# A change to a kernel

A Trainium2 kernel in raw Bass. Each change is traced through the code before it is run; then its result is given, and at the end why.

## The inputs

From the reference program:

~~~python
kernel_name = 'mk_xattn_seq_d2_seqx_r8_9d7c83'
~~~

The reference program's inputs, by name, type and shape:

~~~text
x: float32 [32, 64, 128]
ctx_768: float32 [32, 64, 96]
L0_xattn_Wq1: float32 [128, 1024]
L0_xattn_Wk1: float32 [128, 1024]
L0_xattn_Wv1: float32 [128, 1024]
L0_xattn_Wo1: float32 [1024, 128]
L0_xattn_bo1: float32 [128]
L0_xattn_Wq2: float32 [128, 1024]
L0_xattn_Wk2: float32 [96, 1024]
L0_xattn_Wv2: float32 [96, 1024]
L0_xattn_Wo2: float32 [1024, 128]
L0_xattn_bo2: float32 [128]
L0_xattn_Wp: float32 [128, 1024]
L0_xattn_bp: float32 [1024]
L0_xattn_Wf: float32 [512, 128]
L0_xattn_bf: float32 [128]
L0_xattn_g1: float32 [128]
L0_xattn_b1: float32 [128]
L0_xattn_g2: float32 [128]
L0_xattn_b2: float32 [128]
L0_xattn_g3: float32 [128]
L0_xattn_b3: float32 [128]
L1_xattn_Wq: float32 [128, 128]
L1_xattn_bq: float32 [128]
L1_xattn_Wk: float32 [96, 128]
L1_xattn_bk: float32 [128]
L1_xattn_Wv: float32 [96, 128]
L1_xattn_bv: float32 [128]
L1_xattn_Wo: float32 [128, 128]
L1_xattn_bo: float32 [128]
L1_xattn_ln_g: float32 [128]
L1_xattn_ln_b: float32 [128]
L1_xattn_W1: float32 [128, 512]
L1_xattn_b1: float32 [512]
L1_xattn_W2: float32 [512, 128]
L1_xattn_b2: float32 [128]
~~~

## The kernel

This version passes the check below. Parts that the changes do not touch are left out, as marked.

~~~python
import concourse.bass as bass
from concourse import mybir
from contextlib import ExitStack
F32 = mybir.dt.float32
F32R = mybir.dt.float32r
ACT = mybir.ActivationFunctionType
ALU = mybir.AluOpType
AX = mybir.AxisListType
B, N, D, C = 32, 64, 128, 96
H, DH = 16, 64
H1 = D // H
FF = 4 * D
EPS = 1e-5
ROWS = 128
TILES = B * N // ROWS
T = 2
GB = T * ROWS // N
GR = T * ROWS
GROUPS = TILES // T
PAIRS = H // 2
BANK = 512
SELF, CROSS, GEGLU, CROSS2, FFN = range(5)
PHASES = 5
WITH_CTX = (CROSS, CROSS2)
K_BY_DVE = (3, 4)
Z_BY_ACT = (0, 1, 2)
def copiers(kind, i):
    if kind in ("fa", "fb"):
        return 1, 1
    if kind == "wt":
        return (1, 0) if i % 2 == 0 else (0, 1)
    if kind == "k":
        return (0, 1) if i in K_BY_DVE else (1, 0)
    if kind == "z":
        return (2, 0) if i in Z_BY_ACT else (1, 1)
    if kind in ("x", "qk", "at", "up1"):
        return 1, 0
    return 0, 1
class Step:
    def __init__(self, phase, first, turn=None, turns=1):
        self.phase, self.first, self.turn, self.turns = phase, first, turn, turns
        self.parity = first % 2
    def ahead(self, k):
        if self.first + k < GROUPS:
            return Step(self.phase, self.first + k, self.turn, self.turns)
        assert self.turn is None
        return Step(self.phase + 1, self.first + k - GROUPS) if self.phase + 1 < PHASES else None
    def before(self):
        return Step(self.phase, self.first - 1, self.turn, self.turns) if self.first > 0 else None
    def at(self, scale, offset=0):
        if self.turn is None:
            return self.first * scale + offset
        return self.turn * (2 * scale) + (self.first * scale + offset)
class Counts:
    def __init__(self):
        self.total, self.value, self.uses, self.start = {}, {}, [], {}
        self.fold(SELF)
        self.x(SELF, 0)
        self.x(SELF, 1)
        self.fold(CROSS)
        self.p(SELF, 0)
        for p in range(PHASES):
            for g in range(GROUPS):
                self.group(p, g)
    def tick(self, name, key, n=1):
        self.total[name] = self.total.get(name, 0) + n
        self.value[(name, *key)] = self.total[name]
    def use(self, kind, p, g, i=0):
        self.tick("full", (kind, p, g, i))
        for name, n in zip(("act", "dve"), copiers("up1" if kind == "up" and p == FFN else kind, i)):
            self.tick(name, (kind, p, g, i), n)
        self.uses.append((kind, p, g, i))
    def fold(self, p):
        for kind, n in (("wt", 6), ("fa", 4), ("fb", 4)):
            for i in range(n):
                self.use(kind, p, 0, i)
    def x(self, p, g):
        if p != CROSS2:
            for name in ("stats", "mean", "rstd", "biased"):
                self.tick(name, (p, g))
            if p == FFN:
                self.tick("summed2", (p, g))
        self.tick("normed", (p, g))
        if p != CROSS2:
            self.tick("high", (p, g))
            self.tick("rest", (p, g))
        if p in WITH_CTX:
            self.tick(f"ctx{g % 2}", (p, g), 16)
            self.tick("ctx_turned", (p, g))
        self.use("x", p, g)
    def p(self, p, g):
        for kind, n in {SELF: [("k", 8)], CROSS: [("k", 8)], CROSS2: [("qk", 1), ("v", 1)]}.get(p, [("up", 4)]):
            for i in range(n):
                self.use(kind, p, g, i)
                if kind == "up" and p == GEGLU:
                    self.tick("gelu", (p, g, i))
        if p == CROSS2:
            for t in range(T):
                self.tick("masked", (p, g, t))
    def group(self, p, g):
        self.start[("act", p, g)] = self.total["act"]
        self.start[("dve", p, g)] = self.total["dve"]
        self.start[("uses", p, g)] = len(self.uses)
        one, two = Step(p, g).ahead(1), Step(p, g).ahead(2)
        if p in (SELF, CROSS):
            for t in range(T):
                self.softmax(p, g, t)
            if one.phase != GEGLU:
                self.p(one.phase, one.first)
            for t in range(T):
                for i in range(4):
                    self.use("z", p, g, 4 * t + i)
# ... lines 113 to 147 left out
    def softmax(self, p, g, t):
        for name in ("scores", "max", "shifted", "exp"):
            self.tick(name, (p, g, t))
        if p != CROSS2:
            for name in ("sums", "recip", "probs"):
                self.tick(name, (p, g, t))
    def turned(self, p, g, t):
        for c in range(2):
            self.tick("turned", (p, g, t, c))
        self.tick("pt_act", (p, g, t))
        if p != CROSS2:
            self.tick("pt_dve", (p, g, t))
    def finish(self, p, g):
        self.use("at", p, g)
        self.use("wo", p, g)
    def linear(self, of, step):
        v = of(step.first)
        if step.turn is None:
            return v
        per = of(step.first + 2) - v
        for n in range(1, step.turns):
            assert of(step.first + 2 * n) == v + n * per, step
        return step.turn * per + v
    def at(self, name, step, *rest, kind=None):
        head = (name,) if kind is None else (name, kind)
        tail = rest if kind is None else (rest or (0,))
        return self.linear(lambda g: self.value[(*head, step.phase, g, *tail)], step)
    def start_of(self, name, step):
        return self.linear(lambda g: self.start[(name, step.phase, g)], step)
    def bank(self, kind, step, i=0):
        return self.uses.index((kind, step.phase, step.first, i)) % 3
def attention_blocks(nc, w, out):
    cnt = Counts()
    ctx = ExitStack()
    with ctx:
        def sb(name, shape, dt=F32):
            return ctx.enter_context(nc.sbuf_tensor(name, shape, dt))
        def ps(name, shape):
            return ctx.enter_context(nc.psum_tensor(name, shape, F32))
        def sem(name):
            return ctx.enter_context(nc.semaphore(name))
# ... lines 189 to 215 left out
        kt = sb("kt", [D, GB, H, N])
# ... lines 217 to 235 left out
        BIAS = 100
        FIRST_VECTORS = {G1: "L0_xattn_g1", B1_: "L0_xattn_b1", BIAS + BO1: "L0_xattn_bo1"}
        VECTORS = {G2: "L0_xattn_g2", B2_: "L0_xattn_b2", G3: "L0_xattn_g3", B3_: "L0_xattn_b3", G4: "L1_xattn_ln_g",
# ... lines 239 to 244 left out
        full = sem("stage_full")
        act = sem("stage_copied_act")
        dve = sem("stage_copied_dve")
        scores = sem("scores")
        maxed = sem("maxed")
# ... lines 250 to 286 left out
        def row_slice(buf, step, t=0, n=1):
            return buf[:, bass.ds(step.at(T * D, t * D), n * D)]
        def each_group(eng, body, tail_ffn=2):
            for p in range(PHASES):
                lead, tail = (2 if p == CROSS2 else 0), (tail_ffn if p == FFN else 2)
                for g in range(lead):
                    body(Step(p, g))
                turns = (GROUPS - tail - lead) // 2
                with eng.Fori(0, turns) as turn:
                    body(Step(p, lead, turn, turns))
                    body(Step(p, lead + 1, turn, turns))
                for g in range(GROUPS - tail, GROUPS):
                    body(Step(p, g))
        def halves(ap):
            return ap.rearrange("p (h n) -> p h n", n=N)
        def loads_of(p):
            for key, name in zip("kqv", ("Wk", "Wq", "Wv")):
                k = C if p == CROSS and key != "q" else D
                yield key, raw[p][key][0:k, :], w[f"L0_xattn_{name}{p + 1}"]
            yield "o", raw[p]["o"].rearrange("p (a d) -> p a d", d=D), \
                w[f"L0_xattn_Wo{p + 1}"].rearrange("(a p) d -> p a d", p=128)
        def parts(kind, buf, c, e, k):
            if kind == "fa":
                return buf[0:k, 8 * c:8 * c + 8, :].rearrange("p (q e) d -> p q e d", e=2)[:, :, e, :]
            return buf[0:k, e, 4 * c:4 * c + 4, :]
        def key_copy(s, i):
            bank = stage[cnt.bank("k", s, i)]
            return (kt[:, :, 2 * i:2 * i + 2, :].rearrange("p b h n -> p h b n"),
                    bank[:, :].rearrange("p (h b n) -> p h b n", h=2, b=GB))
        def value_copy(s, i, b):
            t, e, c = i // 4, i // 2 % 2, i % 2
            bank = stage[cnt.bank("z", s, i)]
            return (zt[64 * e:64 * e + 64, 2 * t + b, 4 * c:4 * c + 4, :],
                    bank[64 * b:64 * b + 64, :].rearrange("p (a d) -> p a d", a=4))
        block = ctx.enter_context(nc.Block())
        @block.sync
        def _(sp):
            x = w["x"].rearrange("b n d -> (b n) d").rearrange("(t p) d -> p t d", p=ROWS)
            def load_rows(q):
                n = TILES // 4
                sp.dma_start(rows[:, q * n * D:(q + 1) * n * D].rearrange("p (t d) -> p t d", d=D),
                             x[:, q * n:(q + 1) * n, :]).then_inc(loaded_rows[q > 0], 16)
            def load_vector(dst, name, signal):
                if dst < BIAS:
                    v = w[name].rearrange("(c p) -> p c", p=128)
                    with nc.allow_non_contiguous_dma(reason="vectors of at most 1024 values"):
                        sp.dma_start(cols[:, dst:dst + v.shape[1]], v).then_inc(signal, 16)
                else:
                    sp.dma_start(bias[:, dst - BIAS, :], w[name][None, :].to_broadcast([128, D])).then_inc(signal, 16)
            for key, dst, s in loads_of(SELF):
                sp.dma_start(dst, s).then_inc(loaded_w[SELF][key], 16)
            load_rows(0)
            for dst, name in FIRST_VECTORS.items():
                load_vector(dst, name, loaded_first)
            for key, dst, s in loads_of(CROSS):
                sp.dma_start(dst, s).then_inc(loaded_w[CROSS][key], 16)
            for q in range(1, 4):
                load_rows(q)
            for dst, name in VECTORS.items():
                load_vector(dst, name, loaded_small)
            for dst, s in ((wp[:, :], w["L0_xattn_Wp"]), (w1[:, :], w["L1_xattn_W1"]),
                           (wf[:, :, :], w["L0_xattn_Wf"].rearrange("(a p) d -> p a d", p=128)),
                           (w2[:, :, :], w["L1_xattn_W2"].rearrange("(a p) d -> p a d", p=128)),
                           (wq1[:, :], w["L1_xattn_Wq"]), (wk1[:, :], w["L1_xattn_Wk"]),
                           (wv1[:, :], w["L1_xattn_Wv"]), (wo1[:, :], w["L1_xattn_Wo"])):
                sp.dma_start(dst, s).then_inc(loaded_ffn, 16)
            c = w["ctx_768"].rearrange("b n d -> (b n) d").rearrange("(t p) d -> p t d", p=ROWS)
            def load_ctx(step):
                sp.dma_start(ctx_in[step.parity][:, :, :],
                             c[:, bass.ds(step.at(T), T), :]).then_inc(ctx_loaded[step.parity], 16)
            for p in WITH_CTX:
                for g in range(2):
                    if p == CROSS2:
                        sp.wait_ge(ctx_turned, cnt.at("ctx_turned", Step(CROSS, GROUPS - 2 + g)))
                    load_ctx(Step(p, g))
                with sp.Fori(0, GROUPS // 2 - 1) as turn:
                    for g in range(2):
                        sp.wait_ge(ctx_turned, cnt.at("ctx_turned", Step(p, g, turn, GROUPS // 2 - 1)))
                        load_ctx(Step(p, g + 2, turn, GROUPS // 2 - 1))
            o = out.rearrange("b n d -> (b n) d").rearrange("(t p) d -> p t d", p=ROWS)
            def store(step):
                sp.wait_ge(dve, cnt.at("dve", step, kind="down"))
                sp.dma_start(o[:, bass.ds(step.at(T), T), :],
                             row_slice(rows2, step, 0, T).rearrange("p (t d) -> p t d", d=D)).then_inc(stored, 16)
            with sp.Fori(0, GROUPS // 2 - 1) as turn:
                store(Step(FFN, 0, turn, GROUPS // 2 - 1))
                store(Step(FFN, 1, turn, GROUPS // 2 - 1))
            store(Step(FFN, GROUPS - 2))
            store(Step(FFN, GROUPS - 1))
            sp.wait_ge(stored, 16 * GROUPS)
        @block.tensor
        def _(pe):
            def stage_for(kind, step, i=0):
                n = cnt.uses.index((kind, step.phase, step.first, i))
                return n, stage[n % 3]
            def wait_stage(n, group):
                if group is not None:
                    into = n - cnt.start[("uses", group.phase, group.first)]
                    if into == 2:
                        pe.wait_ge(dve, cnt.start_of("dve", group))
                    if into < 3:
                        return
# ... lines 389 to 393 left out
                if a:
                    pe.wait_ge(act, cnt.at("act", Step(p, g, turn, turns), i, kind=kind))
                if v:
                    pe.wait_ge(dve, cnt.at("dve", Step(p, g, turn, turns), i, kind=kind))
            def three(dst, weights, moving, start=True):
                (wh, wr), (mh, mr) = weights, moving
                nc.tensor.matmul(dst, wh, mh, start=start, stop=False)
                nc.tensor.matmul(dst, wh, mr, start=False, stop=False)
                return nc.tensor.matmul(dst, wr, mh, start=False, stop=True)
            def fold(p):
                s0 = Step(p, 0)
                for m, key in enumerate("kqv"):
                    k = C if p == CROSS and key != "q" else D
                    pe.wait_ge(loaded_w[p][key], 16)
                    for c in range(2):
                        n, bank = stage_for("wt", s0, 2 * m + c)
                        wait_stage(n, None)
                        for q in range(4):
                            last = nc.tensor.transpose(bank[:, q * 128:q * 128 + k],
                                                       raw[p][key][0:k, (4 * c + q) * 128:(4 * c + q + 1) * 128],
                                                       ident[0:k, 0:k])
                        last.then_inc(full, 1)
                pe.wait_ge(act, cnt.at("act", s0, 4, kind="wt"))
                pe.wait_ge(dve, cnt.at("dve", s0, 5, kind="wt"))
                k = kdim[p]
                for i in range(4):
                    c, e = divmod(i, 2)
                    n, bank = stage_for("fa", s0, i)
                    wait_stage(n, None)
                    for q in range(4):
                        last = nc.tensor.matmul(bank[0:k, q * D:(q + 1) * D],
                                                turned_w["k"][64 * e:64 * e + 64, 4 * c + q, 0:k],
                                                turned_w["q"][64 * e:64 * e + 64, 4 * c + q, :], start=True, stop=True)
                    last.then_inc(full, 1)
                pe.wait_ge(loaded_w[p]["o"], 16)
                for i in range(4):
                    c, e = divmod(i, 2)
                    n, bank = stage_for("fb", s0, i)
                    wait_stage(n, None)
                    for q in range(4):
                        last = nc.tensor.matmul(bank[0:k, q * D:(q + 1) * D],
                                                turned_w["v"][64 * e:64 * e + 64, 4 * c + q, 0:k],
                                                raw[p]["o"][64 * e:64 * e + 64, (4 * c + q) * D:(4 * c + q + 1) * D],
                                                start=True, stop=True)
                    last.then_inc(full, 1)
            def x_step(s, group):
                n, bank = stage_for("x", s)
                wait_stage(n, group)
                pe.wait_ge(normed, cnt.at("normed", s))
                if s.phase in WITH_CTX:
                    pe.wait_ge(ctx_loaded[s.parity], cnt.at(f"ctx{s.parity}", s))
                    for t in range(T):
                        last = nc.tensor.transpose(bank[0:C, GR + t * ROWS:GR + (t + 1) * ROWS],
# ... lines 447 to 450 left out
                last.then_inc(full, 1)
            def p_step(s, group):
                par = s.parity
                if s.phase != CROSS2:
                    pe.wait_ge(rest, cnt.at("rest", s))
                if s.phase in (SELF, CROSS):
                    k = kdim[s.phase]
                    if s.phase == SELF and group is None:
                        pe.wait_ge(act, cnt.at("act", Step(SELF, 0), 3, kind="fb"))
                        pe.wait_ge(dve, cnt.at("dve", Step(SELF, 0), 3, kind="fb"))
                    for i in range(8):
                        n, bank = stage_for("k", s, i)
                        wait_stage(n, group)
                        for e in range(2):
                            last = three(bank[:, e * GR:(e + 1) * GR],
                                         [m[0:k, 2 * i + e, :] for m in fold_a[s.phase]],
                                         [m[0:k, :] for m in src[par]])
                        last.then_inc(full, 1)
                elif s.phase == CROSS2:
                    n, bank = stage_for("qk", s)
                    wait_stage(n, group)
                    nc.tensor.matmul(bank[:, 0:GR], wq1[:, :], xT[par][:, :], start=True, stop=True)
                    nc.tensor.matmul(bank[:, GR:2 * GR], wk1[:, :], cT[par][:, :], start=True, stop=True)\
                        .then_inc(full, 1)
                    n, bank = stage_for("v", s)
                    wait_stage(n, group)
                    for t in range(T):
                        last = nc.tensor.matmul(bank[:, t * D:(t + 1) * D], cT[par][:, t * ROWS:(t + 1) * ROWS],
                                                wv1[:, :], start=True, stop=True)
                    last.then_inc(full, 1)
                else:
                    if s.turn is None and s.first == 0:
                        pe.wait_ge(rest_w, 1 if s.phase == GEGLU else 2)
                    for i in range(4):
                        n, bank = stage_for("up", s, i)
                        wait_stage(n, group)
                        if s.phase == GEGLU:
                            three(bank[:, 0:GR], [m[:, i * 128:(i + 1) * 128] for m in wp_s], [m[:, :] for m in src[par]])
                            last = three(bank[:, GR:2 * GR], [m[:, FF + i * 128:FF + (i + 1) * 128] for m in wp_s],
                                         [m[:, :] for m in src[par]])
                        else:
                            last = three(bank[:, 0:GR], [m[:, i * 128:(i + 1) * 128] for m in w1_s],
                                         [m[:, :] for m in src[par]])
                        last.then_inc(full, 1)
            def scores_step(s, t):
                if s.phase == CROSS2:
                    pe.wait_ge(masked, cnt.at("masked", s, t))
                stat = (qT if s.phase == CROSS2 else xT)[s.parity]
                for c in range(2):
                    for b in range(2):
                        last = nc.tensor.matmul(scp[64 * b:64 * b + 64, 2 * t + c, :],
                                                stat[:, (2 * t + b) * N:(2 * t + b + 1) * N],
                                                kt[:, 2 * t + b, 8 * c:8 * c + 8, :], start=True, stop=True)
                last.then_inc(scores, 1)
            def z_step(s, banks):
                k = kdim[s.phase]
                for i in banks:
                    t, e, c = i // 4, i // 2 % 2, i % 2
                    n, bank = stage_for("z", s, i)
                    wait_stage(n, s)
                    last = three(bank[:, :], [m[0:k, t * ROWS:(t + 1) * ROWS] for m in src[s.parity]],
                                 [m[0:k, e, 4 * c:4 * c + 4, :] for m in fold_b[s.phase]])
                    last.then_inc(full, 1)
            def turn_step(s, t):
                if s.phase == CROSS2:
                    pe.wait_ge(exped, cnt.at("exp", s, t))
                else:
                    pe.wait_ge(probs, cnt.at("probs", s, t))
                for c in range(2):
                    for q in range(4):
                        a = 4 * c + q
                        last = nc.tensor.transpose(scp[:, 2 * t + c, q * 128:(q + 1) * 128],
                                                   pr[t][:, a * 128:(a + 1) * 128], ident[:, :])
                    last.then_inc(turned, 1)
            def out_step(s, t):
                if t == 0:
                    bank, done = out0p, out0
                else:
                    n, bank = stage_for("out1", s)
                    wait_stage(n, s)
                    done = full
                pe.wait_ge(pt_act, cnt.at("pt_act", s, t))
                if s.phase != CROSS2:
                    pe.wait_ge(pt_dve, cnt.at("pt_dve", s, t))
                for a in range(PAIRS):
                    if s.phase != CROSS2 and a % 4 == 0:
                        i = 4 * t + 2 + a // 4
                        pe.wait_ge(act, cnt.at("act", s, i, kind="z"))
                        pe.wait_ge(dve, cnt.at("dve", s, i, kind="z"))
                    for b in range(2):
                        if s.phase == CROSS2:
                            v = 2 * (H1 + 1)
                            last = nc.tensor.matmul(bank[64 * b:64 * b + 64, a * v:(a + 1) * v],
                                                    pt[t][:, a, 64 * b:64 * b + 64],
                                                    vb[s.parity][:, 2 * t + b, a, :], start=True, stop=True)
                        else:
                            last = nc.tensor.matmul(bank[64 * b:64 * b + 64, 0:D], pt[t][:, a, 64 * b:64 * b + 64],
                                                    zt[:, 2 * t + b, a, :], start=(a == 0), stop=(a == PAIRS - 1))
                last.then_inc(done, 1)
            def at_step(s, group):
                n, bank = stage_for("at", s)
                wait_stage(n, group)
                pe.wait_ge(dve, cnt.at("dve", s, kind="out1"))
                for t in range(T):
                    last = nc.tensor.transpose(bank[:, t * ROWS:(t + 1) * ROWS], att[:, t, :], ident[:, :])
                last.then_inc(full, 1)
            def wo_step(s, group):
                n, bank = stage_for("wo", s)
                wait_stage(n, group)
                pe.wait_ge(act, cnt.at("act", s, kind="at"))
                for t in range(T):
                    last = nc.tensor.matmul(bank[:, t * D:(t + 1) * D], attT[:, t * ROWS:(t + 1) * ROWS],
                                            wo1[:, :], start=True, stop=True)
                last.then_inc(full, 1)
            def group(s):
                one, two = s.ahead(1), s.ahead(2)
                pe.wait_ge(act, cnt.start_of("act", s))
                pe.wait_ge(dve, cnt.start_of("dve", s) - 1)
                if s.phase in (SELF, CROSS):
                    scores_step(s, 0)
                    scores_step(s, 1)
                    if one.phase != GEGLU:
                        p_step(one, s)
                    z_step(s, (0, 1, 2))
                    turn_step(s, 0)
                    z_step(s, (3,))
                    out_step(s, 0)
                    z_step(s, (4, 5, 6))
                    turn_step(s, 1)
                    z_step(s, (7,))
                    if one.phase == GEGLU:
                        p_step(one, s)
                    x_step(two, s)
                    out_step(s, 1)
                elif s.phase == CROSS2:
                    before, last = s.before(), one.phase != CROSS2
                    if not last:
                        p_step(one, s)
                    scores_step(s, 1)
                    if before:
                        at_step(before, s)
                    turn_step(s, 0)
                    if before:
                        wo_step(before, s)
                    if not last:
                        x_step(two, s)
                    out_step(s, 0)
                    turn_step(s, 1)
                    if not last:
                        scores_step(one, 0)
                    out_step(s, 1)
                    if last:
                        x_step(two, s)
                        p_step(one, s)
                        at_step(s, s)
                        wo_step(s, s)
                else:
                    if one:
                        p_step(one, s)
                    if two:
                        x_step(two, s)
                    n, bank = stage_for("down", s)
                    wait_stage(n, s)
                    wd = wf if s.phase == GEGLU else w2
                    for t in range(T):
                        for i in range(FF // 128):
                            last = nc.tensor.matmul(bank[:, t * D:(t + 1) * D],
                                                    hid[s.parity][:, i, t * ROWS:(t + 1) * ROWS], wd[:, i, :],
                                                    start=(i == 0), stop=(i == FF // 128 - 1))
                    last.then_inc(full, 1)
                    if one and one.phase == CROSS2:
                        scores_step(one, 0)
            pe.wait_ge(made_ident, 2)
            fold(SELF)
            x_step(Step(SELF, 0), None)
            x_step(Step(SELF, 1), None)
            fold(CROSS)
            p_step(Step(SELF, 0), None)
            pe.wait_ge(loaded_ffn, 16 * 8)
            each_group(pe, group)
        @block.scalar
        def _(sc):
            def copy(dst, s):
                return nc.scalar.activation(dst, s, ACT.Copy)
            def fold(p):
                s0, k = Step(p, 0), kdim[p]
                for m, key in enumerate("kqv"):
                    kk = k if key != "q" else D
                    sc.wait_ge(full, cnt.at("full", s0, 2 * m, kind="wt"))
                    bank = stage[cnt.bank("wt", s0, 2 * m)]
                    copy(turned_w[key][:, 0:4, 0:kk],
                         bank[:, :].rearrange("p (q k) -> p q k", q=4)[:, :, 0:kk]).then_inc(act, 1)
                for kind, dst in (("fa", fold_a[p]), ("fb", fold_b[p])):
                    for i in range(4):
                        c, e = divmod(i, 2)
                        sc.wait_ge(full, cnt.at("full", s0, i, kind=kind))
                        bank = stage[cnt.bank(kind, s0, i)]
                        copy(parts(kind, dst[0], c, e, k),
                             bank[0:k, :].rearrange("p (q d) -> p q d", q=4)).then_inc(act, 1)
            def x_step(s):
                sc.wait_ge(full, cnt.at("full", s, kind="x"))
                bank = stage[cnt.bank("x", s)]
                if s.phase == CROSS2:
                    last = copy(xT[s.parity][:, :], bank[:, 0:GR])
                else:
                    g = {SELF: G1, CROSS: G2, GEGLU: G3, FFN: G4}[s.phase]
                    last = nc.scalar.activation(xT[s.parity][:, :], bank[:, 0:GR], ACT.Identity,
                                                scale=cols[:, g:g + 1], bias=cols[:, g + 1:g + 2])
                if s.phase in WITH_CTX:
                    last = copy(cT[s.parity][:, :], bank[0:C, GR:2 * GR])
                last.then_inc(act, 1)
                if s.phase == CROSS2:
                    return
                k = C if s.phase == CROSS else D
                sc.wait_ge(act, cnt.at("act", s, kind="x"))
                copy(src[s.parity][0][0:k, :], (cT if s.phase == CROSS else xT)[s.parity][:, :]).then_inc(high, 1)
            def p_step(s, which=None):
                par = s.parity
                if s.phase in (SELF, CROSS):
                    for i in which:
                        if i in K_BY_DVE:
                            continue
                        sc.wait_ge(full, cnt.at("full", s, i, kind="k"))
                        copy(*key_copy(s, i)).then_inc(act, 1)
                elif s.phase == CROSS2:
                    sc.wait_ge(full, cnt.at("full", s, kind="qk"))
                    bank = stage[cnt.bank("qk", s)]
                    nc.scalar.activation(qT[par][:, :], bank[:, 0:GR], ACT.Identity, bias=cols[:, BQ:BQ + 1])
                    nc.scalar.activation(kT[par][:, :], bank[:, GR:2 * GR], ACT.Identity,
                                         bias=cols[:, BK:BK + 1]).then_inc(act, 1)
                else:
                    for i in range(4):
                        sc.wait_ge(full, cnt.at("full", s, i, kind="up"))
                        bank = stage[cnt.bank("up", s, i)]
                        if s.phase == GEGLU:
                            if i >= 2:
                                sc.wait_ge(dve, cnt.at("dve", s, i - 2, kind="up"))
                            nc.scalar.activation(ge[i % 2][:, :], bank[:, GR:2 * GR], ACT.Gelu,
                                                 bias=cols[:, BP + 4 + i:BP + 5 + i]).then_inc(gelued, 1)
                        else:
                            nc.scalar.activation(hid[par][:, i, :], bank[:, 0:GR], ACT.Gelu,
                                                 bias=cols[:, BF1 + i:BF1 + i + 1]).then_inc(act, 1)
            def exp_step(s, t):
                sc.wait_ge(shifted, cnt.at("shifted", s, t))
                nc.scalar.activation(pr[t][:, :], pr[t][:, :], ACT.Exp, scale=scale[s.phase]).then_inc(exped, 1)
            def pt_step(s, t):
                banks = 2 if s.phase == CROSS2 else 1
                for c in range(banks):
                    sc.wait_ge(turned, cnt.at("turned", s, t, c))
                    last = copy(pt[t][:, 4 * c:4 * c + 4, :],
                                scp[:, 2 * t + c, :].rearrange("p (q n) -> p q n", q=4))
                last.then_inc(pt_act, 1)
            def z_step(s, banks):
                for i in banks:
                    sc.wait_ge(full, cnt.at("full", s, i, kind="z"))
                    for b in range(2 if i in Z_BY_ACT else 1):
                        copy(*value_copy(s, i, b)).then_inc(act, 1)
            def at_step(s):
                sc.wait_ge(full, cnt.at("full", s, kind="at"))
                copy(attT[:, :], stage[cnt.bank("at", s)][:, 0:GR]).then_inc(act, 1)
            def group(s):
                one, two = s.ahead(1), s.ahead(2)
                if s.phase in (SELF, CROSS):
                    exp_step(s, 0)
                    if one.phase == GEGLU:
                        z_step(s, (0,))
                        exp_step(s, 1)
                        z_step(s, (1, 2))
                    else:
                        p_step(one, range(3))
                        exp_step(s, 1)
                        p_step(one, range(3, 8))
                        z_step(s, (0, 1, 2))
                    pt_step(s, 0)
                    z_step(s, (3, 4, 5, 6))
                    pt_step(s, 1)
                    z_step(s, (7,))
                    if one.phase == GEGLU:
                        p_step(one)
                    x_step(two)
                elif s.phase == CROSS2:
                    before, last = s.before(), one.phase != CROSS2
                    if not last:
                        p_step(one)
                    exp_step(s, 0)
                    if before:
                        at_step(before)
                    pt_step(s, 0)
                    if not last:
                        x_step(two)
                    exp_step(s, 1)
                    pt_step(s, 1)
                    if last:
                        x_step(two)
                        p_step(one)
                        at_step(s)
                else:
                    if one:
                        p_step(one)
                    if two:
                        x_step(two)
            sc.wait_ge(made_ident, 2)
            nc.scalar.activation(seen_act[:, :], ident[:, 0:1], ACT.Exp)
            fold(SELF)
            sc.wait_ge(loaded_first, 16 * len(FIRST_VECTORS))
            x_step(Step(SELF, 0))
            x_step(Step(SELF, 1))
            fold(CROSS)
            p_step(Step(SELF, 0), range(8))
            sc.wait_ge(loaded_ffn, 16 * 8)
            copy(wp_s[0][:, :], wp[:, :]).then_inc(high_w, 1)
            copy(w1_s[0][:, :], w1[:, :]).then_inc(high_w, 1)
            sc.wait_ge(loaded_small, 16 * len(VECTORS))
            each_group(sc, group)
        @block.vector
        def _(ve):
            def fold_turn(p):
                s0, k = Step(p, 0), kdim[p]
                for m, key in enumerate("kqv"):
                    kk = k if key != "q" else D
                    ve.wait_ge(full, cnt.at("full", s0, 2 * m + 1, kind="wt"))
                    bank = stage[cnt.bank("wt", s0, 2 * m + 1)]
                    nc.vector.tensor_copy(turned_w[key][:, 4:8, 0:kk],
                                          bank[:, :].rearrange("p (q k) -> p q k", q=4)[:, :, 0:kk]).then_inc(dve, 1)
            def fold_rest(p, kind, dst):
                s0, k = Step(p, 0), kdim[p]
                for i in range(4):
                    c, e = divmod(i, 2)
                    ve.wait_ge(act, cnt.at("act", s0, i, kind=kind))
                    bank = stage[cnt.bank(kind, s0, i)]
                    nc.vector.tensor_tensor(parts(kind, dst[1], c, e, k),
                                            bank[0:k, :].rearrange("p (q d) -> p q d", q=4),
                                            parts(kind, dst[0].bitcast(F32), c, e, k), ALU.subtract).then_inc(dve, 1)
            def stats_step(s):
                buf = rows2 if s.phase == FFN else rows
                for t in range(T):
                    last = nc.vector.bn_stats(stats[s.parity][:, t, :], row_slice(buf, s, t))
                last.then_inc(stated, 1)
                ve.wait_ge(stated, cnt.at("stats", s))
                nc.vector.tensor_copy(seen[:, :], stats[s.parity][:, T - 1, 0:1])
                for t in range(T):
                    last = nc.vector.bn_aggr(mv[s.parity][:, t, :], stats[s.parity][:, t, :])
                last.then_inc(meaned, 1)
                ve.wait_ge(meaned, cnt.at("mean", s))
                nc.vector.tensor_scalar(veps[s.parity][:, :], mv[s.parity][:, :, 1], EPS, None, ALU.add)\
                    .then_inc(epsed, 1)
            def norm_step(s):
                if s.phase == CROSS2:
                    nc.vector.tensor_copy(xn[:, :, :], row_slice(rows, s, 0, T).rearrange("p (t d) -> p t d", t=T))\
                        .then_inc(normed, 1)
                    return
                ve.wait_ge(rooted, cnt.at("rstd", s))
                buf = rows2 if s.phase == FFN else rows
                for t in range(T):
                    last = nc.vector.tensor_scalar(xn[:, t, :], row_slice(buf, s, t), mv[s.parity][:, t, 0:1],
                                                   rstd[s.parity][:, t:t + 1], ALU.subtract, ALU.mult)
                last.then_inc(normed, 1)
            def p_step(s, which=range(4)):
                par = s.parity
                if s.phase in (SELF, CROSS):
                    for i in K_BY_DVE:
                        ve.wait_ge(full, cnt.at("full", s, i, kind="k"))
                        nc.vector.tensor_copy(*key_copy(s, i)).then_inc(dve, 1)
                elif s.phase == CROSS2 and which[0] == 0:
                    ve.wait_ge(full, cnt.at("full", s, kind="v"))
                    bank = stage[cnt.bank("v", s)]
                    for t in range(T):
                        for b in range(2):
                            for e in range(2):
                                h = slice(64 * b, 64 * b + 64)
                                v = bank[h, t * D:(t + 1) * D].rearrange("p (a e d) -> p a e d", e=2, d=H1)[:, :, e, :]
                                vv = bias[h, BV, :].rearrange("p (a e d) -> p a e d", e=2, d=H1)[:, :, e, :]
                                last = nc.vector.tensor_tensor(
                                    vb[par][64 * e:64 * e + 64, 2 * t + b, :, e * (H1 + 1):e * (H1 + 1) + H1],
                                    v, vv, ALU.add)
                    last.then_inc(dve, 1)
                elif s.phase == GEGLU:
                    for i in which:
                        ve.wait_ge(gelued, cnt.at("gelu", s, i))
                        bank = stage[cnt.bank("up", s, i)]
                        nc.vector.scalar_tensor_tensor(hid[par][:, i, :], bank[:, 0:GR], cols[:, BP + i:BP + i + 1],
                                                       ge[i % 2][:, :], op0=ALU.add, op1=ALU.mult).then_inc(dve, 1)
            def max_step(s, t):
                ve.wait_ge(scores, cnt.at("scores", s, t))
                sc3 = scp[:, 2 * t:2 * t + 2, :].rearrange("p c (h n) -> p (c h) n", n=N)
                nc.vector.tensor_reduce(mx[:, t, :], sc3, AX.X, ALU.max).then_inc(maxed, 1)
                ve.wait_ge(maxed, cnt.at("max", s, t))
                nc.vector.tensor_tensor(halves(pr[t][:, :]), sc3, mx[:, t, :, None].to_broadcast([ROWS, H, N]),
                                        ALU.subtract).then_inc(shifted, 1)
            def sum_step(s, t):
                ve.wait_ge(exped, cnt.at("exp", s, t))
                nc.vector.tensor_reduce(sm[:, t, :], halves(pr[t][:, :]), AX.X, ALU.add).then_inc(summed, 1)
                ve.wait_ge(summed, cnt.at("sums", s, t))
                nc.vector.reciprocal(rc[:, t, :], sm[:, t, :]).then_inc(recip, 1)
            def z_step(s, banks):
                for i in banks:
                    if i not in Z_BY_ACT:
                        ve.wait_ge(full, cnt.at("full", s, i, kind="z"))
                        nc.vector.tensor_copy(*value_copy(s, i, 1)).then_inc(dve, 1)
            def pt_step(s, t):
                ve.wait_ge(turned, cnt.at("turned", s, t, 1))
                nc.vector.tensor_copy(pt[t][:, 4:8, :],
                                      scp[:, 2 * t + 1, :].rearrange("p (q n) -> p q n", q=4)).then_inc(pt_dve, 1)
            def out_step(s, t):
                if t == 0:
                    ve.wait_ge(out0, cnt.at("out0", s))
                    bank = out0p
                else:
                    ve.wait_ge(full, cnt.at("full", s, kind="out1"))
                    bank = stage[cnt.bank("out1", s)]
                if s.phase == CROSS2:
                    o = bank[:, 0:H * (H1 + 1)].rearrange("p (h v) -> p h v", v=H1 + 1)
                    nc.vector.reciprocal(rc[:, t, :, None], o[:, :, H1:H1 + 1]).then_inc(normr, 1)
                    ve.wait_ge(normr, cnt.at("norm", s, t))
                    last = nc.vector.tensor_tensor(att[:, t, :].rearrange("p (h v) -> p h v", v=H1), o[:, :, 0:H1],
                                                   rc[:, t, :, None].to_broadcast([ROWS, H, H1]), ALU.mult)
                    if t == 1:
                        last.then_inc(dve, 1)
                else:
                    r = row_slice(rows, s, t)
                    last = nc.vector.tensor_tensor(r, bank[:, 0:D], r, ALU.add)
                    if t == 1:
                        last.then_inc(dve, 1)
            def wo_step(s):
                ve.wait_ge(full, cnt.at("full", s, kind="wo"))
                bank = stage[cnt.bank("wo", s)]
                nc.vector.tensor_tensor(row_slice(rows2, s, 0, T).rearrange("p (t d) -> p t d", t=T),
                                        bank[:, 0:GR].rearrange("p (t d) -> p t d", t=T),
                                        bias[:, None, BO3, :].to_broadcast([ROWS, T, D]), ALU.add).then_inc(dve, 1)
            def group(s):
                one, two = s.ahead(1), s.ahead(2)
                if s.phase in (SELF, CROSS):
                    stats_step(two)
                    max_step(s, 0)
                    max_step(s, 1)
                    if one.phase != GEGLU:
                        p_step(one)
                    sum_step(s, 0)
                    norm_step(two)
                    sum_step(s, 1)
                    z_step(s, (0, 1, 2))
                    pt_step(s, 0)
                    z_step(s, (3, 4))
                    out_step(s, 0)
                    z_step(s, (5, 6))
                    pt_step(s, 1)
                    z_step(s, (7,))
                    if one.phase == GEGLU:
                        p_step(one)
                    out_step(s, 1)
                elif s.phase == CROSS2:
                    before, last = s.before(), one.phase != CROSS2
                    max_step(s, 0)
                    if before:
                        out_step(before, 1)
                    if last:
                        max_step(s, 1)
                    if two.phase == FFN:
                        stats_step(two)
                    norm_step(two)
                    if not last:
                        p_step(one)
                        max_step(s, 1)
                    if before:
                        wo_step(before)
                    out_step(s, 0)
                    if last:
                        stats_step(s.ahead(3))
                        out_step(s, 1)
                        wo_step(s)
                else:
                    if s.phase == GEGLU:
                        if two.phase != CROSS2:
                            stats_step(two)
                        p_step(one, (0, 1))
                        norm_step(two)
                        p_step(one, (2, 3))
                    elif two:
                        norm_step(two)
                        if s.ahead(3):
                            stats_step(s.ahead(3))
                    ve.wait_ge(full, cnt.at("full", s, kind="down"))
                    if s.phase == GEGLU:
                        ve.wait_ge(biased, cnt.at("biased", s))
                    else:
                        ve.wait_ge(summed2, cnt.at("summed2", s))
                    bank = stage[cnt.bank("down", s)]
                    r = row_slice(rows if s.phase == GEGLU else rows2, s, 0, T)
                    nc.vector.tensor_tensor(r, bank[:, 0:GR], r, ALU.add).then_inc(dve, 1)
            fold_turn(SELF)
            ve.wait_ge(loaded_rows[0], 16)
            stats_step(Step(SELF, 0))
            stats_step(Step(SELF, 1))
            fold_rest(SELF, "fa", fold_a[SELF])
            norm_step(Step(SELF, 0))
            fold_rest(SELF, "fb", fold_b[SELF])
            ve.wait_ge(full, cnt.at("full", Step(SELF, 0), kind="x"))
            norm_step(Step(SELF, 1))
            fold_turn(CROSS)
            fold_rest(CROSS, "fa", fold_a[CROSS])
            fold_rest(CROSS, "fb", fold_b[CROSS])
            p_step(Step(SELF, 0))
            ve.wait_ge(loaded_rows[1], 48)
            ve.wait_ge(loaded_small, 16 * len(VECTORS))
            each_group(ve, group, tail_ffn=4)
        @block.gpsimd
        def _(gp):
            nc.gpsimd.memset(ident[:, :], 0.0).then_inc(made_ident, 1)
            gp.wait_ge(made_ident, 1)
            nc.gpsimd.affine_select(out=ident[:, :], in_=ident[:, :], compare_op=ALU.not_equal, fill=1.0, base=0,
                                    pattern=[[-1, 128]], channel_multiplier=1).then_inc(made_ident, 1)
            nc.gpsimd.memset(neghalf[:, :], -0.5).then_inc(made_half, 1)
            nc.gpsimd.memset(headmask[:, :], 1.0).then_inc(made_mask, 1)
            gp.wait_ge(made_mask, 1)
            nc.gpsimd.affine_select(out=headmask[:, :], in_=headmask[:, :], compare_op=ALU.is_ge, fill=0.0, base=0,
                                    pattern=[[-H1, H]], channel_multiplier=1).then_inc(made_mask, 1)
            gp.wait_ge(made_mask, 2)
            nc.gpsimd.affine_select(out=headmask[:, :], in_=headmask[:, :], compare_op=ALU.is_ge, fill=0.0, base=H1 - 1,
                                    pattern=[[H1, H]], channel_multiplier=-1).then_inc(made_mask, 1)
            for n in range(2):
                nc.gpsimd.memset(vb[n][:, :, :, :], 0.0).then_inc(made_vb, 1)
            gp.wait_ge(made_vb, 2)
            for n in range(2):
                for e in range(2):
                    one = (e + 1) * (H1 + 1) - 1
                    nc.gpsimd.memset(vb[n][64 * e:64 * e + 64, :, :, one:one + 1], 1.0).then_inc(made_vb, 1)
            def rstd_step(s):
                gp.wait_ge(epsed, cnt.at("rstd", s))
                nc.gpsimd.tensor_tensor(rstd[s.parity][:, :], veps[s.parity][:, :], neghalf[:, :], ALU.pow)\
                    .then_inc(rooted, 1)
            def bias_step(s):
                if s.phase == CROSS2:
                    return
                gp.wait_ge(normed, cnt.at("normed", s))
                buf = rows2 if s.phase == FFN else rows
                r = row_slice(buf, s, 0, T)
                r3 = r.rearrange("p (t d) -> p t d", t=T)
                b = {SELF: BO1, CROSS: BO2, GEGLU: BFF, FFN: BLAST}[s.phase]
                nc.gpsimd.tensor_tensor(r3, r3, bias[:, None, b, :].to_broadcast([ROWS, T, D]), ALU.add)\
                    .then_inc(biased, 1)
                if s.phase == FFN:
                    gp.wait_ge(biased, cnt.at("biased", s))
                    nc.gpsimd.tensor_tensor(r, r, row_slice(rows, s, 0, T), ALU.add).then_inc(summed2, 1)
            def rest_step(s):
                if s.phase == CROSS2:
                    return
                k = C if s.phase == CROSS else D
                gp.wait_ge(high, cnt.at("high", s))
                hp, rp = src[s.parity]
                nc.gpsimd.tensor_tensor(rp[0:k, :], (cT if s.phase == CROSS else xT)[s.parity][:, :],
                                        hp.bitcast(F32)[0:k, :], ALU.subtract).then_inc(rest, 1)
            def mask_step(s, group):
                gp.wait_ge(act, cnt.at("act", s, kind="qk"))
                for t in range(T):
                    if group.phase == CROSS2:
                        gp.wait_ge(scores, cnt.at("scores", group, t))
                    for b in (2 * t, 2 * t + 1):
                        last = nc.gpsimd.tensor_tensor(kt[:, b, :, :],
                                                       kT[s.parity][:, None, b * N:(b + 1) * N].to_broadcast([D, H, N]),
                                                       headmask[:, :, None].to_broadcast([D, H, N]), ALU.mult)
                    last.then_inc(masked, 1)
            def group(s):
                one, two = s.ahead(1), s.ahead(2)
                if s.phase != FFN and two.phase != CROSS2:
                    rstd_step(two)
                if s.phase in (SELF, CROSS):
                    bias_step(two)
                    for t in range(T):
                        gp.wait_ge(recip, cnt.at("recip", s, t))
                        nc.gpsimd.tensor_tensor(halves(pr[t][:, :]), halves(pr[t][:, :]),
                                                rc[:, t, :, None].to_broadcast([ROWS, H, N]), ALU.mult).then_inc(probs, 1)
                    rest_step(two)
                else:
                    if one and one.phase == CROSS2:
                        mask_step(one, s)
                    if one is None or one.phase == FFN:
                        three = s.ahead(3)
                        if three:
                            rstd_step(three)
                    if two:
                        rest_step(two)
                        bias_step(two)
            gp.wait_ge(loaded_first, 16 * len(FIRST_VECTORS))
            gp.wait_ge(made_half, 1)
            gp.wait_ge(made_mask, 3)
            gp.wait_ge(made_vb, 6)
            for g in range(2):
                rstd_step(Step(SELF, g))
            for g in range(2):
                bias_step(Step(SELF, g))
                rest_step(Step(SELF, g))
            for n, (whole, s) in enumerate(((wp, wp_s), (w1, w1_s))):
                gp.wait_ge(high_w, n + 1)
                nc.gpsimd.tensor_tensor(s[1][:, :], whole[:, :], s[0].bitcast(F32)[:, :], ALU.subtract).then_inc(rest_w, 1)
            gp.wait_ge(loaded_small, 16 * len(VECTORS))
            each_group(gp, group, tail_ffn=4)
_OUTS = [((B, N, D), "float32")]
def kernel(**inputs):
    import numpy as _np
    import concourse.bacc as _bacc
    from concourse import mybir as _mybir
    from concourse.bass_utils import run_bass_kernel_spmd as _run
    nc = _bacc.Bacc("TRN2", target_bir_lowering=False, num_devices=1)
    arrays, aps = {}, {}
    for name, value in inputs.items():
        a = _np.ascontiguousarray(value)
        arrays[f"in_{name}_dram"] = a
        aps[name] = nc.dram_tensor(f"in_{name}_dram", a.shape, _mybir.dt.from_np(a.dtype), kind="ExternalInput").ap()
    outs = [nc.dram_tensor(f"out_{i}_dram", shape, _mybir.dt.from_np(_np.dtype(dtype)), kind="ExternalOutput").ap()
            for i, (shape, dtype) in enumerate(_OUTS)]
    attention_blocks(nc, aps, outs[0])
    r = _run(nc, [arrays], core_ids=[0])
    return r.results[0]["out_0_dram"]
~~~

## The check

Each version is built for the chip and then run in the instruction-level simulator with its race detector on. The run must end, and the outputs must be finite and agree with the reference within bounds. A version can fail by a data race, a semaphore race, a deadlock, NaN or inf, wrong values, a read of memory that it has not written, or a refusal by the build. The simulator fills memory that was never written with NaN and refuses most reads of bytes that still belong to an earlier tile. The race detector takes semaphore waits and drains, with what follows from them, as order. Queue order serves between TensorE's matmuls and transposes, except in the row-tile case below; on another engine it does not order a compute instruction's write after an earlier compute instruction's read, whatever the distance. It also counts as data races, when nothing orders them, two engines on one PSUM bank and 32-partition quadrant, reads included; two matmuls from different row tiles of one tiling mode into one bank and quadrant; and two Pool instructions in which different Q7 cores both read or both write the same 16 partitions, the cores being counted from each operand's start partition. A wait on an engine's compute instruction covers its earlier compute instructions. Most reads of SBUF or PSUM bytes last written under another tensor's name are refused, padding included.

## Change 1, to the kernel above

~~~diff
--- before.py
+++ after.py
@@ -22,7 +22,7 @@
 SELF, CROSS, GEGLU, CROSS2, FFN = range(5)
 PHASES = 5
 WITH_CTX = (CROSS, CROSS2)
-K_BY_DVE = (3, 4)
+K_BY_DVE = (4, 5)
 Z_BY_ACT = (0, 1, 2)
 def copiers(kind, i):
     if kind in ("fa", "fb"):
@@ -717,9 +717,9 @@
                         exp_step(s, 1)
                         z_step(s, (1, 2))
                     else:
-                        p_step(one, range(3))
+                        p_step(one, range(4))
                         exp_step(s, 1)
-                        p_step(one, range(3, 8))
+                        p_step(one, range(4, 8))
                         z_step(s, (0, 1, 2))
                     pt_step(s, 0)
                     z_step(s, (3, 4, 5, 6))
@@ -883,11 +883,11 @@
                     stats_step(two)
                     max_step(s, 0)
                     max_step(s, 1)
+                    sum_step(s, 0)
                     if one.phase != GEGLU:
                         p_step(one)
-                    sum_step(s, 0)
+                    sum_step(s, 1)
                     norm_step(two)
-                    sum_step(s, 1)
                     z_step(s, (0, 1, 2))
                     pt_step(s, 0)
                     z_step(s, (3, 4))
@@ -1014,11 +1014,11 @@
                 if s.phase != FFN and two.phase != CROSS2:
                     rstd_step(two)
                 if s.phase in (SELF, CROSS):
-                    bias_step(two)
                     for t in range(T):
                         gp.wait_ge(recip, cnt.at("recip", s, t))
                         nc.gpsimd.tensor_tensor(halves(pr[t][:, :]), halves(pr[t][:, :]),
                                                 rc[:, t, :, None].to_broadcast([ROWS, H, N]), ALU.mult).then_inc(probs, 1)
+                    bias_step(two)
                     rest_step(two)
                 else:
                     if one and one.phase == CROSS2:
~~~

### Trace

1. The diff, hunk by hunk.
 - `K_BY_DVE` goes from (3, 4) to (4, 5): who copies k banks into `kt`, and the values on `act` and `dve`.
 - ACT group: k0..k3 come before `exp_step(s, 1)`, and `range(4, 8)` after it.
 - DVE group: `sum_step(s, 1)` moves ahead of `norm_step(two)`, and sum 0 ahead of `p_step(one)`. Touches `sm`, `rc`, `xn`, `summed`, `recip`, `normed`.
 - GpSimd group: `bias_step(two)` moves behind both probs multiplies. Touches `rows`, `biased`.

2. Counts. `copiers("k", i)` gives (0, 1) for i=4,5 and (1, 0) otherwise. Relative to a group's start, `act` after k0..k7 is 1,2,3,4,4,4,5,6 and `dve` is 0,0,0,0,1,2,2,2. ACT copies 0,1,2,3 then 6,7, and DVE copies 4 then 5, which is the counted order. The totals stay 6 and 2, so `start_of` and the step per two groups in `linear` keep their values. The prologue (`range(8)` on ACT, `K_BY_DVE` on DVE) follows the same tuple.

3. Could a k copy overwrite `kt` while scores read it? Each copy waits `full` for its own k bank, which PE increments after both `scores_step` calls. The Trainium skill says matmuls complete in program order, so the wait covers those reads. The slices `2 * i:2 * i + 2` are disjoint. The next scores wait `act` at the group start and `dve` at start minus 1. That minus 1 leaves out one late increment, while k4 and k5 lie well before it. Closed.

4. Stage banks, period 3: k6 reuses k3's bank (now ACT), k7 k4's (DVE), z0 k5's (now DVE). The printed tail of `wait_stage` waits `act` and `dve` according to a and v; the lines that set them (389 to 393) are left out, so only that form is known. Each k bank has one reader, so no two engines read one bank and quadrant.

5. Does the new order close a cycle? For SELF with g=0, a middle g=3, and g=7 (where `one` is CROSS 0):
 - DVE runs max 0, max 1, then sum 0, which waits exp 0, first on ACT and needing only `shifted` 0.
 - PE fills k0..k2, then k3 after k0 is copied, k4 after k1, k5 after k2. ACT copies k0..k3 with no need of DVE's k copies.
 - ACT then reaches exp 1, whose `shifted` came from max 1. DVE takes k4 and k5, then sum 1.
 - k6 needs k3, k7 needs k4, z0 needs k5. All are reached.
 - GpSimd needs recip 0 and recip 1, neither of which now waits on the norm or the bias.
 - `norm_step(two)` waits `rooted`, from `rstd_step(two)` at the head of GpSimd's group, fed by `stats_step(two)`. `bias_step(two)` then meets `normed`.
 - `rest_step(two)` waits `high`, which needs PE's `x_step(two)` and hence `normed`; neither waits on the bias.
 In CROSS g=7 `p_step` comes late on all engines, and sum 0, sum 1, norm run without it. No cycle.

6. Does `norm_step(two)` overwrite `xn` under PE? The earlier reader, `x_step` in the previous group, precedes `scores_step(s, 0)` on PE, and DVE has waited `scores`. On `mv`, the next `bn_aggr` writes after a wait on `stated`, incremented behind the norm, so that read is covered. `rstd` is rewritten only after `epsed`, later still. `rc` for the next group is written after `out_step`, whose PE source waited `probs`.

7. The moved bias. `out_step` adds into `rows` of s with no wait on `biased`. Can it run before `bias_step(s)`? That bias is issued in group s-2, now behind that group's probs. The probs of group s follow it on GpSimd; PE's `turn_step` waits them, and DVE waits `out0` or `full` behind that. A wait on a compute instruction covers the engine's earlier compute instructions, so the chain holds. For s=0 and 1 the bias is in the prologue. GEGLU waits `biased` explicitly. The bias still waits `normed`, which covers the DVE reads in stats and norm and the earlier phase's writes to the slice.

8. `pr`: sum reads `pr[t]`, and GpSimd rewrites it after `recip`, behind the reduce. `reciprocal` waits `summed`. Operands are unchanged in kind, so no new legality question arises; GpSimd still touches only SBUF. Each semaphore's single incrementing engine is unchanged, and values are the same arithmetic.

9. Weighing. No cycle, race or miscount appears. The riskiest access is the unguarded `rows` read in `out_step` after the later bias, closed by `pe.wait_ge(probs, cnt.at("probs", s, t))`. The remaining doubt is the left-out middle of `wait_stage`. The forecast is a pass.

Verdict before the run: it passes the check (chance of passing: 92 in 100).

### Result

The version failed with a data race.

~~~text
RaceCondition: Single-core race (core 0)
READ(kt) without proper synchronization with prior op WRITE(kt) which is DVE instruction #40, but this READ is only synchronized with DVE instructions through #39.
Prior Instruction I-3923 : DVE TensorCopy wait:S[stage_full]>=36 out=[dt.float32@kt_set+640:[[4096, 128], [64, 2], [1024, 4], [1, 64]]] in=[dt.float32@stage2_set:[[512, 128], [1, 512]]]  update:S[stage_copied_dve]++1
Current Instruction I-457 :  PE Matmult out=[dt.float32@scp_set+512:[[2048, 64], [1, 512]]] in=[dt.float32@kt_set+512:[[4096, 128], [1, 512]], dt.float32@xT0_set:[[256, 128], [1, 64]]] start_tensor_calc=True stop_tensor_calc=True tile_size=(128, 64) tile_position=(0, 0) 
~~~

## Trying a fix

The write is DVE #40, the prologue's k5 copy: it waits `stage_full` 36 and writes `kt` at 640, inside the PE read from 512. The prologue makes 22 DVE fold increments, then k4 gives `dve` 23 and k5 24. Group 0's `cnt.start_of("dve", s) - 1` is 23, so it stops at #39, k4. Step 3 missed that only `out_step` makes the omitted increment late, and group 0 follows none. With (3, 4), k7's bank reuse made PE wait for k4, the last DVE copy; with (4, 5) k5's bank is next used in group 0. That k0 write, with `into` 0, is exposed too. A repair must order k5 before group 0. One wait ahead of `each_group` covers both places; later groups keep their omitted `out1`.

~~~diff
--- before.py
+++ after.py
@@ -627,4 +627,5 @@
             fold(CROSS)
             p_step(Step(SELF, 0), None)
+            pe.wait_ge(dve, cnt.start_of("dve", Step(SELF, 0)))
             pe.wait_ge(loaded_ffn, 16 * 8)
             each_group(pe, group)
~~~

The added wait asks for `dve` 24, so both the first scores and the first reuse of k5's bank follow DVE #40. PE has already issued every prologue k bank, and DVE's copies need only those `full` counts, so no cycle arises. No increment, count or allocation changes. In later groups the k copies precede z copies and `out1`. The remaining risk is a fault in the reordered groups that this early stop hid. Chance of passing: 91 in 100.

The patched version passed the check.

The patched version passed, which confirms the cause; it was not run on a chip. The wait cures the fault. No run tested the stage-bank race alone. "later groups keep their omitted `out1`" holds after SELF and CROSS groups and after every CROSS2 group but the last; GEGLU and FFN groups end in `down` and the last CROSS2 group in `wo`, so `out_step` is not the only step that makes the omitted increment. The k7 wait under (3, 4) rests partly on left-out lines 389 to 393.

## Why change 1 failed

A wait for a group's starting count minus one is safe only if nothing in that group needs the omitted increment's instruction to be done, or if another wait covers it before the access that does. `Counts.__init__` places the prologue's k copies directly before SELF 0, so there it is a k copy. Until the change, `wait_stage` likely covered that copy. On a chip the same order is missing: the Trainium skill's architecture overview says engines run independently and unsynchronised access to shared memory is a real hazard.

The trace in hindsight. Step 3 is the false step: "That minus 1 leaves out one late increment, while k4 and k5 lie well before it." It took every group to follow a full group. Setting `self.p(SELF, 0)` beside the first `self.group(p, g)` in `Counts.__init__`, and asking which increment the minus 1 omits there, would have shown the gap.

Step 4 listed z0 as the next user of k5's bank. That holds inside a group, but after the prologue the next user is group 0's k0, which returns early from `wait_stage`. The period-3 argument was not applied to the prologue. Step 9's "No cycle, race or miscount appears" is false with these, as to the race. Step 2's relative counts hold, and so does step 5's finding of no cycle, as the patched version's run to the end bears out.

To carry over. When a change moves or reorders an engine's copies and a consumer waits for that engine's count minus one, work out which increment is left out wherever the code before the wait differs, the first group after the prologue included, and check whether another wait still covers it after the change.
